# A change to a kernel

A Trainium2 kernel in raw Bass. Each change is traced through the code before it is run; then its result is given, and at the end why.

## The inputs

From the reference program:

~~~python
kernel_name = 'mk_gnn_ffn_d2_gnn_r8_8fb75c'
~~~

The reference program's inputs, by name, type and shape:

~~~text
x: float32 [1250, 512]
src: int32 [20000]
dst: int32 [20000]
edge_weight: float32 [20000]
L0_gnn_eps: float32 []
L0_gnn_W1: float32 [512, 1024]
L0_gnn_b1: float32 [1024]
L0_gnn_g1: float32 [1024]
L0_gnn_be1: float32 [1024]
L0_gnn_W2: float32 [1024, 512]
L0_gnn_b2: float32 [512]
L0_gnn_g2: float32 [512]
L0_gnn_be2: float32 [512]
L0_ffn_gate_w: float32 [1, 512, 8]
L0_ffn_experts: float32 [8, 512, 512]
L1_gnn_weight: float32 [512, 512]
L1_ffn_rw: float32 [7, 512]
L1_ffn_rb: float32 [7]
L1_ffn_w1: float32 [8, 512, 2048]
L1_ffn_b1: float32 [8, 2048]
L1_ffn_w2: float32 [8, 2048, 512]
L1_ffn_b2: float32 [8, 512]
~~~

## The kernel

This version passes the check below. Parts that the changes do not touch are left out, as marked.

~~~python
from contextlib import ExitStack
import numpy as np
import concourse.bass as bass
from concourse import mybir
F32 = mybir.dt.float32
F32R = mybir.dt.float32r
F16 = mybir.dt.float16
BF16 = mybir.dt.bfloat16
I32 = mybir.dt.int32
ACT = mybir.ActivationFunctionType
ALU = mybir.AluOpType
X = mybir.AxisListType.X
N = 1250
D = 512
TR = 125
NT = N // TR
KD = D // 128
# ... lines 18 to 22 left out
NW = -(-N // WIN)
# ... lines 24 to 30 left out
NE = 8
TOP = N // NE
PLACES = 160
NP = NE * PLACES
CH = PLACES // 2
NG = NP // 128
FAR = 3000
HID1 = 2048
EPS = 1e-5
FLOOR = 1e-10
SINKHORN = 8
# ... lines 42 to 47 stand in the diff
def shape_constants():
    c = np.zeros((128, C_END), np.float32)
    p = np.arange(128)
    c[:, C_ID:C_ID + 128] = np.eye(128)
    c[:, C_ONE:C_ONE + 128] = 1
    c[:, C_BLK:C_BLK + 128] = p[:, None] // 16 == p[None] // 16
# ... lines 54 to 60 left out
    c[:, C_I32:C_I32 + WIN] = np.arange(WIN)
    c[:, C_W2K:C_W2K + NW] = KEY * np.arange(NW)
    c[:, C_BLKNO:C_BLKNO + NB] = (2 * np.arange(EQ)[None] + np.arange(2)[:, None]).reshape(-1)
    c[:, C_PLACE:C_PLACE + NE] = PLACES * np.arange(NE)
    c[:, C_FIRST:C_FIRST + NE] = p[:, None] == 16 * np.arange(NE)
    c[:, C_MASK:C_MASK + NE * NT] = np.arange(NE * NT) % NT != 0
    c[:, C_FAR] = FAR + p
# ... lines 68 to 78 stand in the diff
XN_AT = REG + 6 * NT * ND + 2 * NT * D * 4 + 2 * KD * N * 4 + 4096
A0_BYTES = NT * ND * 2
ROWS = NT * D * 4
COLS = KD * N * 4
class Record:
    pass
class Room:
    def __init__(self, nc, start):
        self.nc, self.next = nc, start
    def __call__(self, name, shape, dtype):
        width = {F32: 4, F32R: 4, I32: 4, F16: 2, BF16: 2}[dtype]
        start = -(-self.nc.sbuf_base // 32) * 32
        buffer = self.nc.alloc_sbuf_tensor_at(name, shape, dtype, offset=start + self.next)
        self.next += -(-int(np.prod(shape[1:])) * width // 32) * 32
        return buffer
class Steps:
    def __init__(self, semaphore):
        self.engine, self.semaphore, self.n = None, semaphore, 0
    def on(self, engine):
        self.engine = engine
        return self
    def mark(self, ins):
        ins.then_inc(self.semaphore, 1)
        self.n += 1
        return self.n
# ... lines 104 to 111 stand in the diff
def halves(ap):
    return ap.rearrange("p (q h) -> p q h", h=2)
def phase_edges(nc, sem, g):
    room = Room(nc, g.scratch_at)
    raw_i = room("edge_ints", [EQ, 2, 2 * EB], I32)
    wraw = room("edge_w", [EQ, 2 * EB], F32)
    win_i = room("edge_win", [EQ, 2 * EB], I32)
    rem_i = room("edge_rem", [EQ, 2 * EB], I32)
# ... lines 120 to 133 left out
    at = Record()
    loaded = sem("e_loaded")
    later_loaded = sem("e_later_loaded")
    turned = sem("e_turned")
    loads = [
        (g.small[:, :], g.consts_d[:, 0:C_I10]), (raw_i[:, 0, :], g.src.rearrange("(q e) -> q e", q=EQ)),
        (raw_i[:, 1, :], g.dst.rearrange("(q e) -> q e", q=EQ)),
# ... lines 141 to 147 stand in the diff
        (g.vecrows[24:28, :], g.gnn0_b2.rearrange("(t p) -> t p", p=128)),
        (g.vecrows[28:32, :], g.gnn0_g2.rearrange("(t p) -> t p", p=128)),
        (g.vecrows[32:36, :], g.gnn0_be2.rearrange("(t p) -> t p", p=128)),
        (g.vecrows[36:68, :], g.b2.rearrange("e (t p) -> (e t) p", p=128)),
        (g.vecrows[68:96, :], g.rw.rearrange("n (t p) -> (n t) p", p=128)),
        (g.b1rows[:, :], g.b1.rearrange("e (t p) -> (e t) p", p=128)),
        (g.gate[:, :, :], g.gate_w[0].rearrange("(k p) e -> p k e", p=128)),
        (g.rb_col[0:7, :], g.rb.rearrange("(n a) -> n a", a=1)),
    ]
    def weighted_rows(eng, mark, b0, b1):
        d = g.D_all[:, b0:b1, :, :]
        for c in range(3):
            mark(eng.tensor_tensor(d[:, :, 1 + c, :], d[:, :, 0, :],
                                   parts[:, b0:b1, c:c + 1].to_broadcast([EB, b1 - b0, WIN]), ALU.mult))
    with nc.Block() as block:
        @block.sync
        def _(sp):
            for to, of in loads:
                sp.dma_start(to, of).then_inc(loaded, 16)
            for to, of in later_loads:
                sp.dma_start(to, of).then_inc(later_loaded, 16)
            sp.dma_start(g.x_rows[:, :, :], g.x.rearrange("(t p) d -> p t d", p=TR)).then_inc(g.x_loaded, 16)
        @block.vector
        def _(v):
            s = g.steps.on(v)
            v.wait_ge(loaded, 16 * len(loads))
            s.mark(v.tensor_copy(g.i10[:, :], i10f[0:EB, :]))
            s.mark(v.memset(g.zeros[:, :], 0.0))
# ... lines 176 to 180 left out
            s.mark(v.scalar_tensor_tensor(out=keyrem[:, 0, :], in0=win_i[:, :], scalar=float(KEY),
                                          in1=raw_i[:, 0, :], op0=ALU.mult, op1=ALU.add))
            at.keyed = s.mark(v.tensor_copy(keyrem[:, 1, :], rem_i[:, :]))
# ... lines 184 to 222 left out
        def _(t):
            t.wait_ge(loaded, 16 * len(loads))
            t.wait_ge(g.steps.semaphore, at.keyed)
# ... lines 226 to 231 left out
            t.wait_ge(g.steps.semaphore, at.spread)
# ... lines 233 to 236 left out
            t.wait_ge(g.steps.semaphore, at.bounded)
# ... lines 238 to 243 left out
            t.transpose(g.psum[:, 3, 128:256], g.b1rows[:, :], g.ident[:, :]).then_inc(turned, 1)
def phase_adjacency(nc, sem, g):
    room = Room(nc, g.scratch_at)
# ... lines 247 to 251 left out
    PAIRS = SLOTS // 2
    made = sem("a_made")
    used = sem("a_used")
    more_made = sem("a_more_made")
    more_used = sem("a_more_used")
    summed = sem("a_summed")
    drained = sem("a_drained")
    copied = sem("a_copied")
# ... lines 260 to 271 left out
    with nc.Block() as block:
        @block.vector
        def _(v):
# ... lines 275 to 279 left out
            for w in range(NW):
                i, j = divmod(w, GROUP)
                lo, hi = bounds[j]
                for p in range(PAIRS):
                    v.wait_ge(used, w * PAIRS + p + 1)
# ... lines 285 to 300 left out
        def _(t):
            t.sem_inc(used, PAIRS)
# ... lines 303 to 308 left out
            for w in range(NW):
# ... lines 310 to 330 left out
                for p in range(PAIRS):
# ... lines 332 to 337 left out
                    ins.then_inc(used, 1)
# ... lines 339 to 346 left out
                t.matmul(ps[:, 0:128], g.zeros[0:EB, :], g.zeros[0:EB, :], start=False, stop=True,
                         skip_group_check=True).then_inc(summed, 1)
# ... lines 349 to 351 left out
        def _(a):
            for w in range(NW):
                par = w % 2
                ps = banks(par).rearrange("p (c a w) -> p c a w", c=NT, a=4)
                a.wait_ge(summed, w + 1)
                a.wait_ge(parts_free, w + 1)
                a.activation(WP[:, par], ps[:, :, 1:4, :], ACT.Copy).then_inc(copied, 1)
                a.activation(g.A0T[:, :, w * WIN:(w + 1) * WIN], ps[:, :, 0, :], ACT.Copy).then_inc(drained, 1)
                i, j = divmod(w, GROUP)
                if j == 0:
                    a.wait_ge(x_turned, i + 1)
                    a.wait_ge(x_gated, i)
                    a.activation(xT[:, :, :], g.psum[:, 6, 0:KD * TR].rearrange("p (k c) -> p k c", k=KD),
                                 ACT.Copy).then_inc(x_copied, 1)
        @block.gpsimd
        def _(q):
            q.sem_inc(parts_free, 2)
            for w in range(NW):
                par = w % 2
                q.wait_ge(copied, w + 1)
# ... lines 372 to 377 left out
class NormSteps:
# ... lines 379 to 382 left out
    def step(self, i):
# ... lines 384 to 389 left out
        if 0 <= i - self.LAG < NT:
# ... lines 391 to 394 left out
            v.scalar_tensor_tensor(out=g.shift[:, t:t + 1], in0=g.meanvar[:, t, 0:1], scalar=-1.0,
                                   in1=g.rstd[:, t:t + 1], op0=ALU.mult, op1=ALU.mult).then_inc(self.sems.ready, 1)
# ... lines 397 to 421 left out
def phase_gnn0(nc, sem, g):
# ... lines 423 to 425 left out
    at = A1_END + A0_BYTES
# ... lines 427 to 432 left out
    room = Room(nc, A1_END + 2 * COLS)
# ... lines 434 to 436 left out
    cut = sem("g0_cut")
    used = sem("g0_used")
    summed = sem("g0_summed")
# ... lines 440 to 447 left out
    shifted = sem("g0_shifted")
# ... lines 449 to 482 left out
    with nc.Block() as block:
        @block.sync
        def _(sp):
            for p in range(KH0 // 2):
                if p < 2:
                    sp.wait_ge(used, 2 * NT + p + 1)
# ... lines 489 to 492 left out
                if p == 1:
                    sp.wait_ge(summed, 3)
                    sp.dma_start(g.W2_raw[:, :, :], g.gnn0_W2.rearrange("(k p) d -> p k d", p=128)).then_inc(
                        g.W2_loaded, 16)
        @block.gpsimd
        def _(q):
# ... lines 499 to 505 stand in the diff
            q.tensor_tensor(g.gate_part[:, :, :], by_tile, g.rstd[:, :].unsqueeze(2).to_broadcast(shape),
                            ALU.mult).then_inc(gate_step, 1)
            q.tensor_tensor(g.gate_base[:, :, :], g.shift[:, :].unsqueeze(2).to_broadcast(shape),
                            gate_sum.unsqueeze(1).to_broadcast(shape), ALU.mult).then_inc(gate_step, 1)
            q.wait_ge(gate_step, 2)
            q.tensor_tensor(g.gate_base[:, :, :], g.gate_base[:, :, :], g.gate_part[:, :, :],
# ... lines 512 to 515 left out
        def _(a):
            def drain0(b):
                lo, hi = BLOCKS[b]
                a.wait_ge(summed, b + 1)
# ... lines 520 to 522 left out
            def drain1(m):
# ... lines 524 to 526 left out
                for b, (lo, hi) in enumerate(BLOCKS):
                    a.activation(g.h1[:, m, lo:hi], g.psum[:, bank1(m, b), 0:hi - lo], ACT.Relu,
                                 bias=bn.shift[:, m:m + 1], scale=bn.scale[:, m:m + 1]).then_inc(m1_drained, 1)
            def cut_hidden(i):
                b, k = order2[i]
                lo, hi = BLOCKS[b]
# ... lines 533 to 535 left out
                a.activation(hhi[:, i % RING2, 0:hi - lo], g.h1[:, k, lo:hi], ACT.Copy).then_inc(h_hi, 1)
            def drain2(b):
                lo, hi = BLOCKS[b]
                a.wait_ge(m2_summed, b + 1)
                for d in range(KD):
                    a.activation(g.yT[:, d, lo:hi], g.psum[:, bank2(b, d), 0:hi - lo],
                                 ACT.Copy).then_inc(m2_drained, 1)
            a.wait_ge(var, NT)
            a.activation(g.dev[:, :], g.meanvar[:, :, 1], ACT.Sqrt, bias=g.eps_col[0:TR, :]).then_inc(dev, 1)
            a.wait_ge(shifted, 1)
            for i, (b, k) in enumerate(order0):
# ... lines 547 to 553 left out
                if i >= RING0:
                    a.wait_ge(used, i - RING0 + 1)
# ... lines 556 to 575 left out
        def _(t):
            for i, (b, k) in enumerate(order0):
# ... lines 578 to 588 left out
                ins.then_inc(used, 1)
                if k == NT - 1:
# ... lines 591 to 597 left out
                    ins.then_inc(summed, 1)
# ... lines 599 to 612 left out
            for i, (b, k) in enumerate(order2):
# ... lines 614 to 628 left out
                if k == KH0 - 1:
                    t.matmul(g.psum[:, bank2(b, 3), 0:2], g.zeros[:, :], g.zeros[:, 0:2], start=False,
                             stop=True, skip_group_check=True).then_inc(m2_summed, 1)
        @block.vector
        def _(v):
# ... lines 634 to 640 left out
            def cut1(m):
# ... lines 642 to 645 left out
                else:
                    v.wait_ge(used, 2 * NT + 4)
                of = raw[p % 2][:, :, m % 2 * 128:(m % 2 + 1) * 128]
                v.tensor_copy(W1_hi[:, m % 2], of).then_inc(w1_hi, 1)
                v.wait_ge(w1_hi, m + 1)
                v.tensor_tensor(W1_lo[:, m % 2], of, W1_hi[:, m % 2].bitcast(F32), ALU.subtract).then_inc(w1_lo, 1)
            def norm1(m):
# ... lines 653 to 661 left out
                v.tensor_tensor(bn.shift[:, c], bn.b[:, c], g.be1v[:, c], ALU.add).then_inc(m1_scaled, 1)
# ... lines 663 to 680 left out
            v.scalar_tensor_tensor(out=g.shift[:, :], in0=g.meanvar[:, :, 0], scalar=-1.0, in1=g.rstd[:, :],
                                   op0=ALU.mult, op1=ALU.mult).then_inc(shifted, 1)
# ... lines 683 to 685 left out
            for t in range(NT):
                v.wait_ge(r_lo, t + 1)
                v.wait_ge(residual, t + 1)
                v.tensor_scalar(g.xn[:, t, :], g.xn[:, t, :], g.eps0[0:TR, :], None, ALU.mult).then_inc(scaled, 1)
# ... lines 690 to 706 left out
            for b, (lo, hi) in enumerate(BLOCKS):
                for d in range(KD):
                    v.wait_ge(m2_drained, KD * b + d + 1)
                    s.mark(v.bn_stats(bn.stats[:, d * 3 + b, :], g.yT[:, d, lo:hi]))
# ... lines 711 to 717 left out
            v.tensor_tensor(bn.shift[:, 0:KD], bn.b[:, 0:KD], g.be2v[:, :], ALU.add).then_inc(m2_scaled, 1)
            v.wait_ge(m2_scaled, 1)
            for d in range(KD // 2, KD):
                s.mark(v.tensor_scalar(g.yT[:, d, :], g.yT[:, d, :], bn.scale[:, d:d + 1], bn.shift[:, d:d + 1],
                                       ALU.mult, ALU.add))
            for d in range(KD // 2, KD):
                s.wait(s.n - (KD // 2 - 1))
                s.mark(v.tensor_scalar(g.yT[:, d, :], g.yT[:, d, :], 0.0, None, ALU.max))
def turn_y(g):
    def produce(t, i, out):
        for d in range(KD):
            ins = t.transpose(out[:, d * 128:(d + 1) * 128], g.yT[:, d, i * TR:(i + 1) * TR], g.ident[:, :])
# ... lines 730 to 739 left out
def phase_route(nc, sem, g, produce, rows):
    room = Room(nc, g.route_at)
    gT = g.gT
    P16 = room("plan_sixteen_times", [TR, NT, NE, 16], F32)
    above_c = room("above_candidate", [128, N], F32)
    assert room.next <= g.route_end
    room = Room(nc, g.route_at2)
    gates = room("gates", [TR, NT, NE], F32)
# ... lines 748 to 770 stand in the diff
    normed = sem("c_normed")
    gated = sem("r_gated")
    copied = sem("r_copied")
    to_sum = sem("r_to_sum")
    moved = sem("r_moved")
    to_count = sem("r_to_count")
    counted = sem("r_counted")
    back = sem("r_back")
    zeroed = sem("r_zeroed")
    w_hi = sem("r_w_hi")
    w_lo = sem("r_w_lo")
    V = g.psum[:, 0:5, 0:2 * TR]
# ... lines 783 to 793 stand in the diff
                    v.wait_ge(produced, i + 1)
                    v.tensor_tensor(g.x_rows[:, i, :], g.x_rows[:, i, :], g.psum[0:TR, i % 4, :],
# ... lines 796 to 802 stand in the diff
                norm.step(i)
            shape = [TR, NT, NE]
            v.wait_ge(stats.ready, NT)
            s.wait()
            s.mark(v.tensor_tensor(gates[:, :, :], gates[:, :, :], g.rstd[:, :].unsqueeze(2).to_broadcast(shape),
                                   ALU.mult))
            s.then(v.tensor_tensor(gate_shift[:, :, :], g.shift[:, :].unsqueeze(2).to_broadcast(shape),
                                   g.x_gates[:, NT * NE:(NT + 1) * NE].unsqueeze(1).to_broadcast(shape), ALU.mult))
            s.then(v.tensor_tensor(gates[:, :, :], gates[:, :, :], gate_shift[:, :, :], ALU.add))
            s.then(v.tensor_scalar(plan[:, :, :], gates[:, :, :], FLOOR, None, ALU.max))
            for i in range(SINKHORN):
# ... lines 814 to 816 left out
                s.then(v.tensor_tensor(plan[:, :, :], plan[:, :, :], rcol[:, :].unsqueeze(1).to_broadcast([TR, NT, NE]),
                                       ALU.mult))
                s.then(v.tensor_reduce(rowsum[:, :], plan[:, :, :], X, ALU.add))
                s.then(v.reciprocal(rrow[:, :], rowsum[:, :]))
                s.then(v.tensor_tensor(plan[:, :, :], plan[:, :, :], rrow[:, :].unsqueeze(2).to_broadcast([TR, NT, NE]),
                                       ALU.mult))
            at.planned = s.mark(v.tensor_copy(P16[:, :, :, :], plan[:, :, :].unsqueeze(3).to_broadcast(
# ... lines 824 to 837 stand in the diff
            s.mark(v.tensor_tensor(above[:, :, :], by_expert, least, ALU.is_gt))
            at.compared = s.mark(v.tensor_tensor(equal[:, :, :], by_expert, least, ALU.is_equal))
            v.wait_ge(back, 2)
            s.mark(v.tensor_reduce(need[:, :], g.psum[0:TR, 7, 0:NE * NT].rearrange("p (e t) -> p e t", e=NE),
                                   X, ALU.add))
            def running():
                s.then(v.tensor_tensor_scan(flat(rank[:, :, :]), g.not_first_tile[0:TR, :],
                                            g.psum[0:TR, 6, 0:NE * NT], 0.0, ALU.mult, ALU.add))
                s.then(v.tensor_tensor(flat(rank[:, :, :]), flat(rank[:, :, :]), g.psum[0:TR, 6, 0:NE * NT],
                                       ALU.subtract))
                s.then(v.tensor_tensor(flat(rank[:, :, :]), flat(rank[:, :, :]), g.psum[0:TR, 5, 0:NE * NT],
                                       ALU.add))
            running()
            s.then(v.tensor_scalar(need[:, :], need[:, :], -1.0, float(TOP), ALU.mult, ALU.add))
            s.then(v.tensor_tensor(rank[:, :, :], rank[:, :, :], need[:, :].unsqueeze(2).to_broadcast([TR, NE, NT]),
                                   ALU.is_le))
            s.then(v.tensor_tensor(rank[:, :, :], rank[:, :, :], equal[:, :, :], ALU.mult))
            s.then(v.tensor_tensor(chosen[:, :, :], above[:, :, :], rank[:, :, :], ALU.add))
            at.active = s.mark(v.scalar_tensor_tensor(out=active[:, :, :], in0=by_expert, scalar=0.5,
                                                      in1=chosen[:, :, :], op0=ALU.is_gt, op1=ALU.mult))
            s.then(v.tensor_reduce(is_out[:, :], chosen[:, :, :].rearrange("p e t -> p t e"), X, ALU.add))
            s.then(v.tensor_scalar(is_out[:, :], is_out[:, :], 1.0, None, ALU.add))
            s.then(v.reciprocal(is_out[:, :], is_out[:, :]))
            v.wait_ge(back, 3)
            running()
            s.then(v.tensor_tensor(rank[:, :, :], rank[:, :, :],
                                   g.place0[0:TR, :].unsqueeze(2).to_broadcast([TR, NE, NT]), ALU.add))
            s.then(v.tensor_tensor(rank[:, :, :], rank[:, :, :], active[:, :, :], ALU.mult))
            s.then(v.tensor_reduce(place[:, :], rank[:, :, :].rearrange("p e t -> p t e"), X, ALU.max))
            s.then(v.scalar_tensor_tensor(out=g.share[:, :], in0=place[:, :], scalar=1.0, in1=is_out[:, :],
                                          op0=ALU.min, op1=ALU.mult))
            s.mark(v.tensor_scalar(g.place_from[:, :], place[:, :], -1.0, 0.0, ALU.add, ALU.max))
            s.then(v.tensor_scalar(is_out[:, :], place[:, :], 1.0, g.far[0:TR, :], ALU.is_lt, ALU.mult))
            s.then(v.scalar_tensor_tensor(out=g.place_to[:, :], in0=place[:, :], scalar=-1.0, in1=is_out[:, :],
# ... lines 872 to 883 stand in the diff
                    ins = t.transpose(g.psum[0:TR, 7, i * NE:(i + 1) * NE], gT[:, i * TR:(i + 1) * TR],
                                      g.ident[0:NE, 0:NE])
                return ins
            for i in range(NT):
# ... lines 888 to 923 stand in the diff
                j = i - 2
                if i < NT:
                    deviation(a, g, stats, i)
# ... lines 927 to 936 stand in the diff
            q.wait_ge(g.w_loaded[0], 16)
            q.tensor_copy(g.ewhi0[:, :, :], g.eraw[:, 0]).then_inc(w_hi, 1)
            q.wait_ge(w_hi, 1)
            q.tensor_tensor(g.ewlo0[:, :, :], g.eraw[:, 0], g.ewhi0[:, :, :].bitcast(F32),
                            ALU.subtract).then_inc(w_lo, 1)
# ... lines 942 to 952 left out
class Gather1:
    RING = 3
    def __init__(self, sem, g):
# ... lines 956 to 958 left out
        self.used = sem("g1_used")
        self.summed = sem("g1_summed")
# ... lines 961 to 963 left out
    def scalar_chunk(self, a, i):
        g, (b, k) = self.g, self.order[i]
        lo, hi = BLOCKS[b]
        if i >= self.RING:
            a.wait_ge(self.used, i - self.RING + 1)
        a.activation(g.a1hi[:, i % self.RING, 0:hi - lo], g.A1T[0:TR, k, lo:hi], ACT.Copy).then_inc(self.hi_cut, 1)
    def scalar_drain(self, a, b):
        g, (lo, hi) = self.g, BLOCKS[b]
        a.wait_ge(self.summed, b + 1)
        for d in range(KD):
            a.activation(g.gthi[:, d, lo:hi], g.psum[:, b % 2 * 4 + d, 0:hi - lo], ACT.Copy).then_inc(self.t_hi, 1)
# ... lines 975 to 982 left out
        lo, hi = BLOCKS[b]
# ... lines 984 to 987 left out
        g, (lo, hi) = self.g, BLOCKS[b]
# ... lines 989 to 998 left out
    def tensor(self, t, rows_cut):
        g = self.g
        for i, (b, k) in enumerate(self.order):
# ... lines 1002 to 1012 left out
            ins.then_inc(self.used, 1)
            if k == NT - 1:
                t.matmul(g.psum[:, b % 2 * 4 + 3, 0:2], g.zeros[:, :], g.zeros[:, 0:2], start=False,
                         stop=True, skip_group_check=True).then_inc(self.summed, 1)
# ... lines 1017 to 1029 left out
def turn_scalar(a, g, turned, moved):
    A = g.A1T
    for i, (r, c0, n) in enumerate(turn_groups()):
        a.wait_ge(turned, i + 1)
        a.activation(A[0:TR, r, c0 * TR:(c0 + n) * TR], g.psum[0:TR, i % 4 * 2, 0:n * TR],
                     ACT.Copy).then_inc(moved, 1)
        a.wait_ge(moved, 2 * i + 1)
        a.activation(A[0:TR, c0:c0 + n, r * TR:(r + 1) * TR],
                     g.psum[0:TR, i % 4 * 2 + 1, 0:n * TR].rearrange("p (c w) -> p c w", c=n),
                     ACT.Copy).then_inc(moved, 1)
def phase_experts(nc, sem, g):
# ... lines 1041 to 1048 left out
    summed = sem("x_summed")
    copied = sem("x_copied")
    stored = [sem("x_stored0"), sem("x_stored1"), sem("x_stored2"), sem("x_stored3")]
    fetched = [sem(f"x_fetched{i}") for i in range(NT // 2)]
    back = [sem(f"x_back{i}") for i in range(NG // 2)]
# ... lines 1054 to 1065 left out
    with nc.Block() as block:
# ... lines 1067 to 1081 left out
        def _(sp):
            sp.wait_ge(sent, 16 * NT)
            for i in range(NG // 2):
                sp.dma_start(g.g_rows[:, 2 * i:2 * i + 2, :],
                             g.placed_d[i * 256:(i + 1) * 256, :].rearrange("(t p) d -> p t d", p=128)
                             ).then_inc(back[i], 16)
            sp.wait_ge(x_lo, NG)
            sp.dma_start(g.W_rows[:, :, :], g.gnn1_weight.rearrange("(o p) d -> p o d", p=128)).then_inc(w2_in, 16)
            for c in range(2 * NE):
# ... lines 1091 to 1095 left out
                sp.wait_ge(copied, c + 1)
                sp.dma_start(g.results_d[c * CH:(c + 1) * CH, :], g.y_rows[:, c % 4, :]).then_inc(stored[c % 4], 16)
        @block.scalar
        def _(a):
            def cut_w(e):
                a.wait_ge(g.w_loaded[e % 2], 16 * (e // 2 + 1))
                if e >= 2:
                    a.wait_ge(summed, 2 * (e - 1))
                else:
                    a.wait_ge(sent, 16 * NT)
                a.activation(cut_buffers(e)[0][:, :, :], g.eraw[:, e % 2], ACT.Copy).then_inc(w_hi, 1)
            turn_scalar(a, g, turned_a, moved_a)
            cut_w(1)
            for i in range(NG):
                a.wait_ge(turned, i + 1)
                a.activation(g.gxhi[:, :, i * 128:(i + 1) * 128],
                             g.psum[:, i % 4, :].rearrange("p (k c) -> p k c", k=KD), ACT.Copy).then_inc(x_hi, 1)
            for e in range(NE):
                if 1 <= e < NE - 1:
                    cut_w(e + 1)
                for h in range(2):
                    c = 2 * e + h
                    a.wait_ge(summed, c + 1)
                    if c >= 4:
                        a.wait_ge(stored[c % 4], 16 * (c // 4))
                    a.activation(g.y_rows[:, c % 4, :], g.psum[0:CH, 4 + c % 4, :], ACT.Copy).then_inc(copied, 1)
            for k in range(KD):
                a.wait_ge(wt, k + 1)
                a.activation(g.WThi[:, k, :], g.psum[:, k, :], ACT.Copy).then_inc(wt_hi, 1)
            for t in range(NT + 2):
                if t >= 2:
# ... lines 1127 to 1129 left out
                    a.activation(g.r1hi[:, t - 2, :], g.xn1[:, t - 2, :], ACT.Copy).then_inc(r_hi, 1)
# ... lines 1131 to 1135 left out
        def _(v):
# ... lines 1137 to 1155 left out
            for t in range(NT + 3):
                if t < NT:
                    v.wait_ge(fetched[t // 2], 32)
                    v.scalar_tensor_tensor(out=g.x_rows[:, t, :], in0=g.fetched_rows[:, t, :],
                                           scalar=g.share[:, t:t + 1], in1=g.x_rows[:, t, :],
                                           op0=ALU.mult, op1=ALU.add).then_inc(added, 1)
# ... lines 1162 to 1170 left out
        def _(t):
            turn_tensor(t, g, turned_a, moved_a)
            t.wait_ge(moved_a, 2 * len(turn_groups()))
            for i in range(NG):
                t.wait_ge(back[i // 2], 16)
# ... lines 1176 to 1181 left out
            for e in range(NE):
# ... lines 1183 to 1185 left out
                for h in range(2):
# ... lines 1187 to 1189 left out
                    if c >= 4:
                        t.wait_ge(copied, c - 3)
                    at = slice(c * CH, (c + 1) * CH)
# ... lines 1193 to 1195 left out
                    ins.then_inc(summed, 1)
# ... lines 1197 to 1203 left out
            t.wait_ge(copied, 2 * NE)
            gather.tensor(t, r_lo)
PAIRS = HID1 // 256
# ... lines 1207 to 1216 left out
    room.next = acc_at + COLS
# ... lines 1218 to 1239 left out
def phase_tree(nc, sem, g, produce, rows, loads):
# ... lines 1241 to 1264 left out
    cut = sem("t_cut")
    hidden = sem("t_hidden")
    active = sem("t_active")
    hi_cut = sem("t_hi")
    lo_cut = sem("t_lo")
    used = sem("t_used")
# ... lines 1271 to 1305 left out
    def where(s):
        return s // 24, s % 24 // 8, s % 8 // 2, s % 2
    with nc.Block() as block:
        @block.sync
        def _(sp):
            for to, of, semaphore in loads:
                sp.dma_start(to, of).then_inc(semaphore, 16)
# ... lines 1313 to 1335 left out
        def _(v):
# ... lines 1337 to 1339 left out
            def cast1(e, p):
                q = p % 4
                v.wait_ge(loaded[p % 2], e * (16 * PAIRS) + 32 * (p // 2 + 1))
                v.wait_ge(used, (e * 2 + p // 4) * 24 + 18 + 2 * q)
# ... lines 1344 to 1357 left out
            def cuts(e, s, last):
                r = (s - 20) % 24
                if r < 8:
                    p = (s - 20) // 24 * 4 + 4 + r // 2
                    at = e
                    if p >= PAIRS:
                        if last:
                            return
                        at, p = e + 1, p - PAIRS
                    (cut2 if r % 2 else cut1)(at, p)
            def drain(e, m):
# ... lines 1369 to 1371 left out
                for d in range(KD):
                    if d < 3:
                        v.wait_ge(y_sum, e * 18 + 3 * m + d + 1)
                    else:
                        v.wait_ge(used, e * STEPS + 24 + 8 * m + 8)
                    v.wait_ge(acc_done, e * 24 + 4 * m + d + 1)
                    v.scalar_tensor_tensor(out=ytmp[:, d, 0:hi - lo], in0=g.psum[:, d, 0:hi - lo],
                                           scalar=g.b2half[:, bass.ds(e * 4 + d, 1)], in1=leafb[:, lo:hi],
                                           op0=ALU.add, op1=ALU.mult).then_inc(y_free, 1)
# ... lines 1381 to 1441 left out
        def _(q):
            q.wait_ge(branched, 2)
            by_node = g.branch[:, :, :, :].rearrange("p t b n -> p t n b")
            q.tensor_tensor(g.pairs[:, :, :].rearrange("p t (n b) -> p t n b", n=2),
                            g.branch[:, :, :, 0:1].to_broadcast([TR, NT, 2, 2]), by_node[:, :, 1:3, :],
                            ALU.mult).then_inc(leaf_step, 1)
            q.wait_ge(leaf_step, 1)
            q.tensor_tensor(g.leaf[:, :, :].rearrange("p t (n b) -> p t n b", n=4),
                            g.pairs[:, :, :].unsqueeze(3).to_broadcast([TR, NT, 4, 2]), by_node[:, :, 3:7, :],
                            ALU.mult).then_inc(leaf_made, 1)
# ... lines 1452 to 1468 left out
        def _(a):
            for i in range(NT + 3):
# ... lines 1471 to 1475 left out
                if 0 <= j < NT:
                    a.wait_ge(turned, j + 1)
                    a.activation(g.fthi[:, :, j * TR:(j + 1) * TR], cols(j), ACT.Copy).then_inc(x_hi, 1)
# ... lines 1479 to 1485 left out
            def hidden_tile(e, s):
# ... lines 1487 to 1491 left out
                a.activation(G[:, s % 3, 0:w], g.psum[:, first_bank(n), 0:w], ACT.Gelu,
                             bias=g.b1cols[:, e * 16 + half * 8 + 2 * q + j:e * 16 + half * 8 + 2 * q + j + 1]
                             ).then_inc(active, 1)
                a.wait_ge(active, n + 1)
                a.wait_ge(used, n + 21)
                a.activation(hhi[:, s % 4, 0:w], G[:, s % 3, 0:w], ACT.Copy).then_inc(hi_cut, 1)
            def leaf_copy(i):
                t0, t1 = 4 * i, min(4 * i + 4, NT)
                a.wait_ge(leaf_turned, i + 1)
                a.activation(g.leaf_rows[:, t0 * TR:t1 * TR], g.psum[0:NE, (4, 7, 4)[i], 0:(t1 - t0) * TR],
                             ACT.Copy).then_inc(leaf_copied, 1)
# ... lines 1503 to 1515 left out
        def _(t):
            t.sem_inc(used, 24)
# ... lines 1518 to 1544 left out
            def first(e, s):
# ... lines 1546 to 1550 left out
                if n >= 3:
                    t.wait_ge(active, n - 1 if n >= 5 else n - 2)
# ... lines 1553 to 1557 left out
            def second(e, s):
# ... lines 1559 to 1563 left out
                for d in range(KD):
# ... lines 1565 to 1569 left out
                    if d == 3:
                        ins.then_inc(used, 1)
# ... lines 1572 to 1623 left out
INPUTS = ["x", "src", "dst", "edge_weight", "gnn0_eps", "gnn0_W1", "gnn0_b1", "gnn0_g1", "gnn0_be1",
          "gnn0_W2", "gnn0_b2", "gnn0_g2", "gnn0_be2", "gate_w", "experts", "gnn1_weight", "rw", "rb",
          "w1", "b1", "w2", "b2", "consts_d", "bits_d"]
def gnn_ffn_kernel(nc, x, src, dst, edge_weight, gnn0_eps, gnn0_W1, gnn0_b1, gnn0_g1, gnn0_be1, gnn0_W2,
                   gnn0_b2, gnn0_g2, gnn0_be2, gate_w, experts, gnn1_weight, rw, rb, w1, b1, w2, b2,
                   consts_d, bits_d, out):
    with ExitStack() as ctx:
        def sem(name):
            return ctx.enter_context(nc.semaphore(name))
        g = Record()
        g.x, g.src, g.dst, g.edge_weight, g.out = x, src, dst, edge_weight, out
        g.gnn0_eps, g.gnn0_W1, g.gnn0_b1, g.gnn0_g1, g.gnn0_be1 = gnn0_eps, gnn0_W1, gnn0_b1, gnn0_g1, gnn0_be1
# ... lines 1636 to 1638 left out
        g.consts_d, g.bits_d = consts_d, bits_d
        g.psum = ctx.enter_context(nc.psum_tensor("psum", [128, 8, 512], F32))
        g.leaf_dram = nc.dram_tensor("leaf_rows", (NE, N), F32).ap()
        g.x_loaded, g.W2_loaded, g.leaf_stored = sem("x_loaded"), sem("W2_loaded"), sem("leaf_stored")
        g.steps = Steps(sem("vector_steps"))
        keep = Room(nc, 0)
        g.small = keep("small_consts", [128, C_I10], F32)
        g.ident = g.small[:, C_ID:C_ID + 128]
        g.ones = g.small[:, C_ONE:C_ONE + 128]
        g.blk16 = g.small[:, C_BLK:C_BLK + 128]
        g.upto = g.small[:, C_TRI:C_TRI + 128]
        g.leafsel = g.small[:, C_LSEL:C_LSEL + 24]
        g.rowno = g.small[:, C_ROW:C_ROW + 1]
        g.iota32 = g.small[:, C_I32:C_I32 + WIN]
        g.w2k = g.small[:, C_W2K:C_W2K + NW]
        g.blkno = g.small[:, C_BLKNO:C_BLKNO + NB]
        g.place0 = g.small[:, C_PLACE:C_PLACE + NE]
# ... lines 1656 to 1662 stand in the diff
        g.gate = keep("gate", [128, KD, NE], F32)
        g.rb_col = keep("rb_col", [7, 1], F32)
        g.vecs = keep("vecs", [128, 96], F32)
        g.b1v, g.g1v, g.be1v = g.vecs[:, 0:8], g.vecs[:, 8:16], g.vecs[:, 16:24]
        g.b2v, g.g2v, g.be2v = g.vecs[:, 24:28], g.vecs[:, 28:32], g.vecs[:, 32:36]
        g.b1cols = keep("b1cols", [128, 128], F32)
        g.b2half = keep("b2half", [128, 32], F32)
        g.zeros = keep("zeros", [128, 128], BF16)
        g.x_gates = keep("x_gates", [TR, (NT + 1) * NE], F32)
        g.gate_base = keep("gate_base", [TR, NT, NE], F32)
        g.bounds = keep("bounds", [1, 2 * NW], I32)
        g.key = keep("key", [EB, NB + SLOTS], F32)
        g.share = keep("share", [TR, NT], F32)
        g.place_to = keep("place_to", [TR, NT], I32)
        g.place_from = keep("place_from", [TR, NT], I32)
        g.stats = keep("stats", [TR, NT, 6], F32)
        g.meanvar = keep("meanvar", [TR, NT, 2], F32)
        g.dev = keep("dev", [TR, NT], F32)
        g.shift = keep("norm_shift", [TR, NT], F32)
        g.eps_col = keep("eps_col", [128, 1], F32)
        g.rstd = keep("rstd", [TR, NT], F32)
        bn = g.bn = Record()
        bn.stats = keep("bn_stats", [128, 12, 6], F32)
        bn.mv = keep("bn_mv", [128, 2], F32)
        bn.mv4 = keep("bn_mv4", [128, KD, 2], F32)
        bn.a = keep("bn_var", [128, KH0], F32)
        bn.b = keep("bn_mean", [128, KH0], F32)
        bn.c = keep("bn_dev", [128, KH0], F32)
        bn.d = keep("bn_rdev", [128, KH0], F32)
        bn.scale = keep("bn_scale", [128, KH0], F32)
        bn.shift = keep("bn_shift", [128, KH0], F32)
        g.route_small = keep.next
        assert keep.next + 32 * 20 <= X_AT, keep.next
        g.x_rows = Room(nc, X_AT)("x_rows", [TR, NT, D], F32)
        room = Room(nc, REG)
# ... lines 1698 to 1706 left out
        room = Room(nc, A1_END + A0_BYTES)
# ... lines 1708 to 1711 left out
        g.gate_part = room("gate_part", [TR, NT, NE], F32)
# ... lines 1713 to 1715 left out
        g.yT = Room(nc, g.y_at)("yT", [128, KD, N], F32)
        g.W2_raw = Room(nc, XN_AT + 4096)("W2_raw", [128, KH0, D], F32)
        phase_gnn0(nc, sem, g)
        room = Room(nc, A1_END)
# ... lines 1720 to 1726 left out
        room = Room(nc, g.y_at + COLS)
        g.gT = room("gates_T", [NE, N], F32)
        g.route_at2 = room.next
        room = Room(nc, places_at)
# ... lines 1731 to 1743 left out
        room = Room(nc, A1_END)
# ... lines 1745 to 1758 left out
        room = Room(nc, REG)
# ... lines 1760 to 1765 left out
def kernel(**inputs):
# ... lines 1767 to 1776 left out
    consts, bits = shape_constants()
# ... lines 1778 to 1789 left out
~~~

## The check

Each version is built for the chip and then run in the instruction-level simulator with its race detector on. The run must end, and the outputs must be finite and agree with the reference within bounds. A version can fail by a data race, a semaphore race, a deadlock, NaN or inf, wrong values, a read of memory that it has not written, or a refusal by the build. The simulator fills memory that was never written with NaN and refuses most reads of bytes that still belong to an earlier tile.

## Change 1, to the kernel above

~~~diff
--- before.py
+++ after.py
@@ -42,6 +42,8 @@
 BLOCKS = [(0, 418), (418, 834), (834, 1250)]
 BW = 418
 SHIFTS = [26, 22, 18, 14, 10, 6, 2, 0]
+HIGH = 5
+DG_TOP, DG_STEP, DG_FIRST, DG_END = 0, 8, 16, 18
 C_ID, C_ONE, C_BLK, C_TRI, C_LSEL, C_LONE, C_ROW = 0, 128, 256, 384, 512, 536, 539
 C_I32, C_W2K, C_BLKNO, C_PLACE, C_FIRST, C_MASK, C_FAR, C_I10 = 540, 572, 612, 772, 780, 788, 868, 869
 C_END = C_I10 + NC
@@ -68,11 +70,18 @@
     i10 = np.full((NT, 128), -1.0)
     i10[:, :TR] = np.arange(N).reshape(NT, TR)
     c[:, C_I10:] = i10.reshape(-1)
-    bits = np.zeros((128, len(SHIFTS)), np.int32)
+    digits = np.zeros((128, DG_END), np.float32)
+    tried = np.zeros((128, len(SHIFTS) + 1), np.float32)
     for r, s in enumerate(SHIFTS):
         limit = 4 if r == len(SHIFTS) - 1 else 16
-        bits[:, r] = np.where(p % 16 < limit - 1, (p % 16 + 1) << s, 0x40000000)
-    return c, bits
+        used = p % 16 < limit - 1
+        tried[:, r] = np.where(used, (p % 16 + 1) * 2.0**s, 0)
+        digits[:, DG_TOP + r] = np.where(used, TOP, 2 * N)
+    for r in range(len(SHIFTS)):
+        digits[:, DG_STEP + r] = (0 if r == HIGH - 1 else tried[:, r + 1]) - tried[:, r]
+    digits[:, DG_FIRST] = tried[:, 0]
+    digits[:, DG_FIRST + 1] = tried[:, HIGH]
+    return c, digits
 X_AT = 9728
 REG = X_AT + NT * D * 4
 A1_END = REG + NT * ND * 4
@@ -104,8 +113,9 @@
     def wait(self, n=None):
         self.engine.wait_ge(self.semaphore, self.n if n is None else n)
     def then(self, ins):
-        self.mark(ins)
+        n = self.mark(ins)
         self.wait()
+        return n
 def pieces(lo, hi):
     return [(t, max(lo, t * TR) - t * TR, min(hi, (t + 1) * TR) - t * TR)
             for t in range(NT) if t * TR < hi and (t + 1) * TR > lo]
@@ -141,7 +151,7 @@
         (wraw[:, :], g.edge_weight.rearrange("(q e) -> q e", q=EQ)), (i10f[:, :], g.consts_d[:, C_I10:C_END]),
     ]
     later_loads = [
-        (g.kshift[:, :], g.bits_d), (g.eps0[:, :], g.gnn0_eps.partition_broadcast(128)),
+        (g.digits[:, :], g.bits_d), (g.eps0[:, :], g.gnn0_eps.partition_broadcast(128)),
         (g.vecrows[0:8, :], g.gnn0_b1.rearrange("(t p) -> t p", p=128)),
         (g.vecrows[8:16, :], g.gnn0_g1.rearrange("(t p) -> t p", p=128)),
         (g.vecrows[16:24, :], g.gnn0_be1.rearrange("(t p) -> t p", p=128)),
@@ -499,7 +509,7 @@
             for t in range(NT):
                 q.wait_ge(normed, t + 1)
                 q.tensor_tensor(g.x_rows[:, t, :], g.x_rows[:, t, :], g.xn[:, t, :], ALU.add).then_inc(residual, 1)
-            q.wait_ge(shifted, 1)
+            q.wait_ge(summed, 3)
             by_tile = g.x_gates[:, 0:NT * NE].rearrange("p (t e) -> p t e", t=NT)
             gate_sum = g.x_gates[:, NT * NE:(NT + 1) * NE]
             shape = [TR, NT, NE]
@@ -748,23 +758,27 @@
     gate_shift = room("gate_shift", [TR, NT, NE], F32)
     zero_rows = room("zero_rows", [128, D], F32)
     plan = room("plan", [TR, NT, NE], F32)
-    above, equal, rank, chosen, active = (room(name, [TR, NE, NT], F32) for name in (
-        "above", "equal", "rank", "chosen", "active"))
+    rank, chosen = (room(name, [TR, NE, NT], F32) for name in ("rank", "chosen"))
+    above, equal, active = (room(name, [TR, NE, NT], BF16) for name in ("above", "equal", "active"))
+    ident16, ones16, upto16, blk16 = (room(name, [128, 128], BF16) for name in (
+        "identity_bf16", "ones_bf16", "upto_bf16", "groups_bf16"))
+    step16 = room("digit_steps_bf16", [128, DG_END - DG_STEP], BF16)
     small = Room(nc, g.route_small)
     colsum = small("colsum", [TR, NE], F32)
     rcol = small("rcol", [TR, NE], F32)
     rowsum = small("rowsum", [TR, NT], F32)
     rrow = small("rrow", [TR, NT], F32)
     bits = small("threshold_bits", [128, 1], I32)
+    low_bits = small("threshold_low_bits", [128, 1], I32)
     cand = small("candidate_bits", [128, 1], I32)
     count = small("count", [128, 1], F32)
-    enough = small("enough", [128, 1], F32)
-    digit = small("digit_bits", [128, 1], I32)
+    enough = small("enough", [128, 1], BF16)
     diag = small("threshold_diag", [128, NE], F32)
     need = small("need", [TR, NE], F32)
     place = small("place", [TR, NT], F32)
     is_out = small("is_out", [TR, NT], F32)
     at = Record()
+    at.tried = [None] * len(SHIFTS)
     produced = sem("c_produced")
     added = sem("c_added")
     stats = norm_sems(sem, "c")
@@ -783,11 +797,15 @@
     by_expert = plan[:, :, :].rearrange("p t e -> p e t")
     def flat(ap):
         return ap.rearrange("p e t -> p (e t)")
+    def make_bf16(v, s):
+        for to, of in ((ident16, g.ident), (ones16, g.ones), (upto16, g.upto), (blk16, g.blk16)):
+            s.mark(v.tensor_copy(to[:, :], of))
+        at.steps_made = s.mark(v.tensor_copy(step16[:, :], g.digits[:, DG_STEP:DG_END]))
     with nc.Block() as block:
         @block.vector
         def _(v):
             s = g.steps.on(v)
-            s.mark(v.memset(bits[:, :], 0))
+            make_bf16(v, s)
             norm = NormSteps(v, s, g, stats)
             for i in range(NT + NormSteps.LAG):
                 if i < NT:
@@ -796,7 +814,7 @@
                                     ALU.add).then_inc(added, 1)
                     v.wait_ge(added, i + 1)
                 else:
-                    if i == NT:
+                    if i == NT + 1:
                         v.wait_ge(moved, 1)
                         s.mark(v.tensor_tensor(gates[:, :, :], g.gate_base[:, :, :],
                                                g.psum[0:TR, 7, 0:NT * NE].rearrange("p (t e) -> p t e", t=NT), ALU.add))
@@ -824,14 +842,22 @@
                 [TR, NT, NE, 16])))
             v.wait_ge(moved, SINKHORN + 2)
             for r, shift in enumerate(SHIFTS):
-                s.then(v.tensor_tensor(cand[:, :], bits[:, :], g.kshift[:, r:r + 1], ALU.bitwise_or))
+                if r:
+                    v.wait_ge(counted, r)
+                if r < HIGH:
+                    at.tried[r] = s.then(v.tensor_copy(cand[:, :], g.psum[:, 7, 16:17]))
+                else:
+                    if r == HIGH:
+                        s.mark(v.tensor_copy(bits[:, :], g.psum[:, 7, 16:17]))
+                    at.tried[r] = s.then(v.tensor_copy(low_bits[:, :], g.psum[:, 7, 17:18]))
+                    s.then(v.tensor_tensor(cand[:, :], bits[:, :], low_bits[:, :], ALU.bitwise_or))
                 s.then(v.tensor_scalar(above_c[:, :].rearrange("p (b c) -> p b c", b=5), V, cand[:, :].bitcast(F32),
                                        0.0, ALU.is_ge, ALU.add, accum_out=count[:, :]))
-                v.tensor_scalar(enough[:, :], count[:, :], float(TOP), float(2**shift), ALU.is_ge,
-                                ALU.mult).then_inc(to_count, 1)
-                v.wait_ge(counted, r + 1)
-                s.then(v.tensor_copy(digit[:, :], g.psum[:, 6, 16:17]))
-                s.then(v.tensor_tensor(bits[:, :], bits[:, :], digit[:, :], ALU.bitwise_or))
+                v.tensor_scalar(enough[:, :], count[:, :], g.digits[:, DG_TOP + r:DG_TOP + r + 1], float(2**shift),
+                                ALU.is_ge, ALU.mult).then_inc(to_count, 1)
+            v.wait_ge(counted, len(SHIFTS))
+            s.then(v.tensor_copy(low_bits[:, :], g.psum[:, 7, 17:18]))
+            s.then(v.tensor_tensor(bits[:, :], bits[:, :], low_bits[:, :], ALU.bitwise_or))
             at.threshold = s.mark(v.tensor_scalar(diag[:, :], g.first16[:, :], bits[:, :].bitcast(F32), None, ALU.mult))
             v.wait_ge(back, 1)
             least = g.psum[0:TR, 7, 0:NE].unsqueeze(2).to_broadcast([TR, NE, NT])
@@ -872,12 +898,13 @@
                                           op0=ALU.add, op1=ALU.add))
         @block.tensor
         def _(t):
-            def gate_block(b):
+            def gate_part(j):
+                b, d = divmod(j, KD)
                 lo, hi = BLOCKS[b]
-                for d in range(KD):
-                    ins = t.matmul(g.psum[0:NE, 4 + b, 0:hi - lo], g.gate[:, d, :], g.yT[:, d, lo:hi],
-                                   start=d == 0, stop=d == KD - 1)
-                ins.then_inc(gated, 1)
+                ins = t.matmul(g.psum[0:NE, 4 + b, 0:hi - lo], g.gate[:, d, :], g.yT[:, d, lo:hi],
+                               start=d == 0, stop=d == KD - 1)
+                if d == KD - 1:
+                    ins.then_inc(gated, 1)
             def gate_turn(b):
                 t.wait_ge(copied, b + 1)
                 for i in ((0, 1, 2), (3, 4, 5), (6, 7, 8, 9))[b]:
@@ -888,36 +915,45 @@
                 if i >= 4:
                     t.wait_ge(added, i - 3)
                 produce(t, i, g.psum[0:TR, i % 4, :]).then_inc(produced, 1)
-                if 3 <= i < 6:
-                    gate_block(i - 3)
-                if i == 7:
-                    gate_turn(0)
-                    gate_turn(1)
+                if 3 <= i < 9:
+                    gate_part(2 * i - 6)
+                    gate_part(2 * i - 5)
+            gate_turn(0)
+            gate_turn(1)
             gate_turn(2).then_inc(moved, 1)
             for i in range(SINKHORN):
                 t.wait_ge(to_sum, i + 1)
                 t.matmul(g.psum[0:TR, 6, 0:NE], g.ones[0:TR, 0:TR], colsum[:, :], start=True,
                          stop=True).then_inc(moved, 1)
+            t.wait_ge(g.steps.semaphore, at.steps_made)
+            for c in range(2):
+                t.matmul(g.psum[:, 7, 16 + c:17 + c], ident16[:, :],
+                         step16[:, DG_FIRST - DG_STEP + c:DG_FIRST - DG_STEP + c + 1], start=c == 0, stop=False,
+                         skip_group_check=True)
             t.wait_ge(g.steps.semaphore, at.planned)
             for i in range(NT):
                 ins = t.transpose(g.psum[:, i // 2, i % 2 * TR:(i % 2 + 1) * TR],
                                   P16[:, i, :, :].rearrange("p e c -> p (e c)"), g.ident[0:TR, 0:TR])
             ins.then_inc(moved, 1)
             for r in range(len(SHIFTS)):
+                column = g.psum[:, 7, 16:17] if r < HIGH else g.psum[:, 7, 17:18]
+                t.wait_ge(g.steps.semaphore, at.tried[r])
+                t.matmul(column, ident16[:, :], step16[:, r:r + 1], start=False, stop=False, skip_group_check=True)
                 t.wait_ge(to_count, r + 1)
-                t.matmul(g.psum[:, 6, 16:17], g.blk16[:, :], enough[:, :], start=True, stop=True).then_inc(counted, 1)
+                t.matmul(column, blk16[:, :], enough[:, :], start=False, stop=True,
+                         skip_group_check=True).then_inc(counted, 1)
             def over_tokens(bank, weights, of):
                 return t.matmul(g.psum[0:TR, bank, 0:NE * NT], weights[0:TR, 0:TR], flat(of[:, :, :]), start=True,
                                 stop=True)
             t.wait_ge(g.steps.semaphore, at.threshold)
             t.matmul(g.psum[0:TR, 7, 0:NE], g.ones[:, 0:TR], diag[:, :], start=True, stop=True).then_inc(back, 1)
             t.wait_ge(g.steps.semaphore, at.compared)
-            over_tokens(7, g.ones, above)
-            over_tokens(6, g.ones, equal)
-            over_tokens(5, g.upto, equal).then_inc(back, 1)
+            over_tokens(7, ones16, above)
+            over_tokens(6, ones16, equal)
+            over_tokens(5, upto16, equal).then_inc(back, 1)
             t.wait_ge(g.steps.semaphore, at.active)
-            over_tokens(6, g.ones, active)
-            over_tokens(5, g.upto, active).then_inc(back, 1)
+            over_tokens(6, ones16, active)
+            over_tokens(5, upto16, active).then_inc(back, 1)
         @block.scalar
         def _(a):
             for i in range(NT + 2):
@@ -927,10 +963,11 @@
                 if 0 <= j < NT:
                     a.wait_ge(stats.ready, j + 1)
                     norm_rows(a, g, rows, j).then_inc(normed, 1)
-                if i in (5, 6, 7):
-                    lo, hi = BLOCKS[i - 5]
-                    a.wait_ge(gated, i - 4)
-                    a.activation(gT[:, lo:hi], g.psum[0:NE, i - 1, 0:hi - lo], ACT.Copy).then_inc(copied, 1)
+                if i in (5, 7, 9):
+                    b = (i - 5) // 2
+                    lo, hi = BLOCKS[b]
+                    a.wait_ge(gated, b + 1)
+                    a.activation(gT[:, lo:hi], g.psum[0:NE, 4 + b, 0:hi - lo], ACT.Copy).then_inc(copied, 1)
         @block.gpsimd
         def _(q):
             q.memset(zero_rows[:, :], 0.0).then_inc(zeroed, 1)
@@ -1656,7 +1693,7 @@
         g.first16 = g.small[:, C_FIRST:C_FIRST + NE]
         g.not_first_tile = g.small[:, C_MASK:C_MASK + NE * NT]
         g.far = g.small[:, C_FAR:C_FAR + 1]
-        g.kshift = keep("kshift", [128, len(SHIFTS)], I32)
+        g.digits = keep("digits", [128, DG_END], F32)
         g.eps0 = keep("eps0", [128, 1], F32)
         g.vecrows = keep("vecrows", [96, 128], F32)
         g.b1rows = keep("b1rows", [128, 128], F32)
~~~

### Trace

1. The hunks in order.
 - Constants: `HIGH = 5` and digit column indices.
 - `shape_constants` returns an fp32 `digits` [128, 18] instead of int32 bits.
 - `Steps.then` returns its count.
 - A later load fills `g.digits`.
 - gnn0 gpsimd: the wait on `shifted` becomes `summed` 3.
 - Route buffers: `above`, `equal`, `active` and `enough` become BF16. Four bf16 [128,128] constants, `step16` [128,10] and `low_bits` are added.
 - `make_bf16` replaces the memset of `bits`. The gates read moves to trip `NT + 1`.
 - Vector rounds read bank 7 columns 16 and 17.
 - Tensor: gate matmuls are split into 12 parts over banks 4 to 6, the turns move after the loop, and bank 7 is seeded and accumulated. The last sums take bf16.
 - Scalar: gate copies move to trips 5, 7, 9.
 - `kshift` becomes `digits`.

2. Digit values. `tried[:, r]` is k·2^s with k = 1..15, and 0 for the unused lane 15; in the last round, where `limit` is 4, k = 1..3 and the other lanes are 0. A step such as r=0 is k·(2^22 − 2^26) = −15k·2^22. The product 15k is at most 225, which fits bf16's 8 significant bits. Step r=4 is −k·2^10 and leaves column 16 with bits only. Step r=6 is −3k for the lanes that stay in use, −4k for the rest. Step r=7 subtracts `tried[:, 7]`, since `tried[:, 8]` is 0. Every value is exact.

3. Are the sums exact in fp32? Column 16 holds multiples of 2^10 below 2^30, 20 significant bits. Column 17 holds at most 15·64 + 15·4 + 3 = 1023. `tensor_copy` to I32 therefore converts exactly, and the OR joins disjoint bits on raw int32. Lane 15 compares a count of at most 1250 with `2 * N` = 2500, so it adds nothing.

4. PSUM bits in bank 7. The seed c=0 has `start=True`: it clears the bank's bits and writes column 16. Seed c=1 has `start=False` on a cleared column. The Trainium skill's PSUM page states that such a matmul overwrites, so column 17 gets `tried[:, 5]`. Later matmuls to both columns are `start=False` and add. No other `start=True` reaches bank 7 until the threshold matmul; the transposes use banks 0 to 4. The open groups are under `skip_group_check=True`.

5. Do the seeds overrun the gates read of bank 7, columns 0:80? The tensor engine first waits on `to_sum` eight times. The vector engine signals those only after the chain from gates to plan, each link waited. The read is complete.

6. Round trips.
 - r=0: the vector wait `moved, SINKHORN + 2` is met by the last transpose, issued after both seeds. The tensor-engine page of the Trainium skill has matmuls complete in program order, so column 16 is ready. The copy completes and `at.tried[0]` is met; only then does the step matmul write bank 7, while the vector engine counts in banks 0 to 4. The group matmul waits `to_count` 1 and raises `counted` to 1.
 - r=5: `counted` 5 is waited, column 16 goes to `bits`, column 17 to `low_bits`; the latter's mark is the later one, so it covers both reads.
 - r=7: after `counted` 8 the vector engine reads column 17. The threshold matmul waits for `at.threshold`, beyond that read.
 No engine pair overlaps in bank 7.

7. SBUF hazards in the rounds. `enough` is rewritten at r+1 after `wait_ge(counted, r + 1)`, so its reader is done. `cand`, `low_bits` and `count` pass through `s.then`. `bits`, no longer memset, is first read in round 5 after its copy is waited.

8. `make_bf16` marks five copies; `at.steps_made` is the fifth, and the tensor engine waits for it before the seeds. The copies read `g.small` and `g.digits`, loaded in the first phase; the completion wait for the later loads is in omitted lines. `DG_FIRST - DG_STEP + 1` = 9 is inside 10 columns.

9. Gate parts: i=3 does j=0,1, i=4 does 2,3 and raises `gated` to 1, i=6 raises it to 2, i=8 does 10,11 and raises it to 3. The scalar engine copies at i=5, 7, 9 from banks 4, 5, 6. Interleaved `produce` groups sit in banks 0 to 3, so no `start` disturbs a gate sum.

10. Could the later copy deadlock? `moved` 1 needs `copied` 3, at scalar trip 9 after `stats.ready` 8. That increment is for t=7, vector trip 7 + LAG. With LAG 3 this is trip 10, before the new wait at trip 11; with LAG 2 it is earlier. `range(NT + NormSteps.LAG)` reaches trip 11 only for LAG of at least 2. The value of LAG is in omitted lines; LAG 2 or 3 closes it. The reader side uses `j = i - 2`, which does not settle it.

11. gnn0 gpsimd wait. It reads `g.rstd` and `g.shift`; does `summed` 3 imply them? The scalar engine waits `shifted` 1 before cutting any order0 chunk, and the sums use those chunks, so the order appears transitive, though the tensor-side waits are omitted. The residual loop runs before the wait, so the vector `residual` waits are still fed; no cycle shows.

12. Operands. Apart from `step16`, whose values step 2 covers, the bf16 outputs are 0, 1 or powers of two, exact. Both matmul operands are bf16 in each changed product. `count`, the accumulator output, stays fp32. A [128,1] fp32 scalar pointer with an immediate is legal for the vector engine.

13. Space. `keep` grows 64 bytes. The assert adds 640, giving 9664 + 4·SLOTS against 9728, so SLOTS up to 16 fits. SLOTS is omitted; 160 blocks over 40 windows average four each. The small buffers total 544 of the 640 bytes. The route room loses 480 bytes and gains 1056, a growth of 576; its upper neighbour is in omitted lines.

14. Forecast: no printed line leads to a failure. The riskiest access is the accumulation in bank 7 read between rounds, closed by `t.wait_ge(g.steps.semaphore, at.tried[r])` and the `counted` waits. The remaining doubt is LAG, SLOTS and the neighbour of the route room.

Verdict before the run: it passes the check (chance of passing: 79 in 100).

### Result

The version passed the check. It also gave the right result on a Trainium2 chip.

## Why change 1 passed

A near version deadlocked:

~~~text
DeadlockException: Deadlock detected!
simulate(): machine quiescent with 51 timeline(s) still parked — deadlock:
  core 0 I-8924: parked on SemWait { wait: SyncWait { sync_type: semaphore, id: 167, ant_name: Some("r_moved"), wait_mode: sem_ge_imm, wait_value: Some(1), wait_reg: None }, receive_overhead_ns: 7 }
  core 0 I-9217: parked on SemWait { wait: SyncWait { sync_type: semaphore, id: 165, ant_name: Some("r_copied"), wait_mode: sem_ge_imm, wait_value: Some(3), wait_reg: None }, receive_overhead_ns: 29 }
[cut]
~~~

From that version to this one:

~~~diff
--- before.py
+++ after.py
@@ -815,5 +815,5 @@
                     v.wait_ge(added, i + 1)
                 else:
-                    if i == NT:
+                    if i == NT + 1:
                         v.wait_ge(moved, 1)
                         s.mark(v.tensor_tensor(gates[:, :, :], g.gate_base[:, :, :],
@@ -964,6 +964,6 @@
                     a.wait_ge(stats.ready, j + 1)
                     norm_rows(a, g, rows, j).then_inc(normed, 1)
-                if i in (6, 8, 10):
-                    b = i // 2 - 3
+                if i in (5, 7, 9):
+                    b = (i - 5) // 2
                     lo, hi = BLOCKS[b]
                     a.wait_ge(gated, b + 1)
~~~

The place most easily broken is the handshake that brings the gate sums back. The vector engine's `v.wait_ge(moved, 1)` needs `gate_turn(2)`. That needs `copied` 3, which the scalar engine raises only in its last copy trip. Before that copy the same trip runs `a.wait_ge(stats.ready, j + 1)` with `j = i - 2`, and `stats.ready` comes from the vector engine's `norm.step(i)`.

Here the last copy is in trip 9, so it needs `stats.ready` 8, given at vector trip 7 + LAG. `if i == NT + 1:` puts the wait in trip 11, after `norm.step(10)`. The code therefore runs without a ring for LAG of at most 3, and LAG of at least 2 is needed for trip 11 to exist.

The near version waited in trip 10, before `norm.step(10)`, and made its last copy in scalar trip 10, needing `stats.ready` 9 from vector trip 8 + LAG. For LAG of 2 or more that is trip 10 or later, so the ring closes. The message names `r_moved` 1 and `r_copied` 3, the vector and tensor ends; the scalar end is cut.

The rule comes from the code: a wait must not stand before the increments that its own signal needs. In the kernel before the change the last copy was in trip 7, needing `stats.ready` 6, from vector trip 5 + LAG.

The trace in hindsight. Step 10 decided it: it found the ring through `moved`, `copied` and `stats.ready`, and bounded LAG to 2 or 3.

Steps 8, 10, 11 and 13 rested partly on left-out lines, and the average of four blocks per window in step 13 was a guess about SLOTS. The pass settles that LAG fits (2 or 3), that the `keep` assert holds (SLOTS at most 16), and that the checker saw no overlap from the larger route room and no race in the changed gnn0 wait. The near version's deadlock agrees with LAG of at least 2. The chip result was right as well.

To carry over. When a copy or a wait moves to another trip of a software-pipelined loop, write down for each engine which trip gives the signal and which trip needs it. Include the earlier waits of the same trip and the lag, and check that no wait stands before the step that feeds it.
